# A change to a kernel

A Trainium2 kernel in raw Bass. Each change is traced through the code before it is run; then its result is given, and at the end why.

## The inputs

From the reference program:

~~~python
kernel_name = 'mk_conv_seq_d2_conv_nchw32_r4_3a845d'
~~~

The reference program's inputs, by name, type and shape:

~~~text
x: float32 [16, 32, 32, 32]
L0_conv_g_weight: float32 [512, 512]
L1_conv_mask: float32 [8, 1, 64, 64]
L1_conv_dw_weight: float32 [32, 1, 3, 3]
L1_conv_pw_weight: float32 [32, 32, 1, 1]
~~~

## The kernel

This version passes the check below.

~~~python
import concourse.bass as bass
from concourse import mybir
from contextlib import ExitStack
def build(nc, x, g_weight, dw_weight, pw_weight, out):
    f32 = mybir.dt.float32
    ALU = mybir.AluOpType
    ACT = mybir.ActivationFunctionType
    N, C, H, W = x.shape
    QUADS = 4
    P = QUADS * C
    G = N // QUADS
    K = 8
    HP, WP = H // K, W // K
    BANK = 512
    PAD = 3
    CW = W + 2 * PAD
    AW = W + 2
    TAPS = 3
    SHIFTS = (1, 3)
    DIRS = ((1, 1), (1, 0), (1, -1), (0, 1))
    ND = len(DIRS)
    PLANES = [(s * dy, s * dx) for s in SHIFTS for dy, dx in DIRS]
    NP = len(PLANES)
    SLOT = (0, 1, 0, 2, 1, 0, 2, 1)
    SUM_SLOT = 2
    SLOTS = 3
    S_ROWS = [(max(0, K * h - PAD), min(H, K * (h + 1) - PAD)) for h in [0] + list(range(HP + 1))]
    T = len(S_ROWS)
    S_IMGS = [(0, G // 2), (G // 2, G)] + [(0, G)] * (T - 2)
    PIECES = [(h, g0, g1, w) for h in range(HP) for g0, g1 in (S_IMGS[:2] if h == 0 else [(0, G)])
              for w in range(0, WP, 2)]
    CEN_FOR = [min(len(PIECES), 2 * (t + 1)) for t in range(T)]
    SR = BANK // (G * W)
    LAST = H // SR - 1
    V_ROWS = [(SR * s, SR * (s + 1)) for s in range(LAST)] + [(SR * LAST, H - SR // 2), (H - SR // 2, H)]
    STRIPS = len(V_ROWS)
    AFTER = [min(t for t in range(T) if S_IMGS[t][1] == G and S_ROWS[t][1] >= min(H, r1 + 1)) for _, r1 in V_ROWS]
    UNITS = [(0,), (1, 2), (3, 4), (5,), (6,), (7,), (8,)]
    UNIT_OF = [i for i, strips in enumerate(UNITS) for _ in strips]
    STAGE_OF = [0, 1, 2, 0, 3, 4, 5]
    N_STAGES = 3
    DVE_SUBTRACTS = [(0, 0), (0, 1), (0, 2), (0, 4), (1, 2), (1, 4), (2, 2)]
    MOVE_AFTER = {(0, 1): 2, (0, 3): 3, (0, 7): 4, (1, 2): 5, (1, 6): 6, (2, 0): 7, (2, 2): 8, (2, 4): 9}
    GATE_AFTER = {(3, 4): 0, (4, 3): 1, (5, 2): 2}
    POOL_UNITS = 4
    RESULT_AFTER = [(3, NP - 1), (4, NP - 1)]
    PE_SUMS = range(2, T - 1)
    SUM_BEFORE_STRIP = {0: 2, 3: 3, 5: 4}
    STORE_AFTER = {2: 0, 4: 1, 6: 2}
    N_WINDOWS = 3
    WARM_BEFORE_W, WARM_BEFORE_X = 2, 2
    WARM_BEFORE_SUM = {2: 2}
    WARM_BEFORE_STRIP = {3: 1, 5: 2}
    gw_v = g_weight.rearrange("(o w) i -> o (w i)", w=WP)
    x_v = x.rearrange("n c (h k) x -> (c h) n (k x)", h=HP)
    dw_v = dw_weight.rearrange("(r c) a i j -> r c (a i j)", r=1).to_broadcast([QUADS, C, TAPS * TAPS])
    pw_v = pw_weight.rearrange("o (r c) a b -> o r (c a b)", r=1).to_broadcast([C, QUADS, C])
    out_v = out.rearrange("(g q) c y x -> (q c) g (y x)", q=QUADS)
    with ExitStack() as ctx:
        def sb(name, shape):
            return ctx.enter_context(nc.sbuf_tensor(name, shape, f32))
        def sem(name):
            return ctx.enter_context(nc.semaphore(name))
        IN_WINDOW = QUADS * SR * G * AW
        stage_at = max(N_WINDOWS * IN_WINDOW, N * K * W + WP * C * HP * WP)
        early = sb("early", [P, stage_at + N_STAGES * G * K * W])
        x_sb = early[:, 0:N * K * W].rearrange("p (n f) -> p n f", n=N)
        w_at = N * K * W
        w_sb = early[:, w_at:w_at + WP * C * HP * WP].rearrange("p (m i k) -> p m k i", m=WP, k=WP)
        wt_at = w_at + WP * C * HP * WP
        wT = early[:, wt_at:wt_at + WP * WP * P].rearrange("p (k m o) -> p k m o", k=WP, m=WP)
        wT_h = early[:, wt_at:wt_at + WP * WP * P].rearrange("p (k m c h) -> p k m h c", k=WP, m=WP, h=HP)
        window = [early[:, i * IN_WINDOW:(i + 1) * IN_WINDOW].rearrange("p (q f) -> p q f", q=QUADS)
                  for i in range(N_WINDOWS)]
        stage = [early[:, stage_at + i * G * K * W:stage_at + (i + 1) * G * K * W] for i in range(N_STAGES)]
        stage += [early[:, i * BANK:(i + 1) * BANK] for i in range(max(STAGE_OF) + 1 - N_STAGES)]
        cen = sb("cen", [P, H + 2 * PAD, G, CW])
        att = sb("att", [P, H + 2, G, AW])
        u = [sb(f"u{j}", [P, (H if dy else K) + dy, G, W + abs(dx)]) for j, (dy, dx) in enumerate(PLANES)]
        m1 = sb("m1", [P, G * K * W])
        m3 = sb("m3", [P, G * K * W])
        eye = sb("eye", [P, (2 * WP - 1) * P])
        pw_sb = sb("pw_sb", [C, QUADS, C])
        dw_sb = sb("dw_sb", [P, TAPS * TAPS])
        w_tap = sb("w_tap", [P, TAPS * TAPS, C])
        wc = sb("wc", [P, TAPS, C])
        wc_last = sb("wc_last", [P, TAPS, C])
        slots = ctx.enter_context(nc.psum_tensor("slots", [P, SLOTS * 2 * BANK], f32))
        acc = ctx.enter_context(nc.psum_tensor("acc", [P, 2 * BANK], f32))
        w_loaded = sem("w_loaded")
        x_loaded = [sem("x_loaded_0"), sem("x_loaded_1")]
        taps_loaded = sem("taps_loaded")
        window_loaded = [sem("window_loaded_0"), sem("window_loaded_1")]
        last_window_dve = sem("last_window_dve")
        last_window_act = sem("last_window_act")
        windows_padded = sem("windows_padded")
        wc_padded = sem("wc_padded")
        stored = [sem(f"stored_{i}") for i in range(len(stage))]
        eye_zeroed = sem("eye_zeroed")
        eye_ready = sem("eye_ready")
        cen_padded = sem("cen_padded")
        att_padded = sem("att_padded")
        w_turned = sem("w_turned")
        wT_ready = sem("wT_ready")
        pw_turned = sem("pw_turned")
        w_tap_ready = sem("w_tap_ready")
        wc_loaded = sem("wc_loaded")
        wc_last_ready = sem("wc_last_ready")
        mixed = sem("mixed")
        cen_ready = sem("cen_ready")
        u_ready = sem("u_ready")
        u_ready_dve = sem("u_ready_dve")
        u_copied = sem("u_copied")
        multiplied = sem("multiplied")
        compared = sem("compared")
        m1_summed = sem("m1_summed")
        summed = sem("summed")
        least = sem("least")
        weighed = sem("weighed")
        att_ready = sem("att_ready")
        convolved = sem("convolved")
        sigmoid_ready = sem("sigmoid_ready")
        gate_ready = sem("gate_ready")
        gated_pool = sem("gated_pool")
        gated = sem("gated")
        def pixels(t):
            return (S_IMGS[t][1] - S_IMGS[t][0]) * (S_ROWS[t][1] - S_ROWS[t][0]) * W
        def u_new(j, t):
            dy = PLANES[j][0]
            r0, r1 = S_ROWS[t]
            return (r0 + (dy if r0 else 0), r1 + dy)
        def u_rows(j, r0, r1, col, t):
            base = 0 if PLANES[j][0] else S_ROWS[t][0]
            return u[j][:, r0 - base:r1 - base, slice(*S_IMGS[t]), col:col + W]
        def subtract(eng, j, t):
            dy, dx = PLANES[j]
            r0, r1 = u_new(j, t)
            g = slice(*S_IMGS[t])
            left, wide = PAD + min(0, dx), W + abs(dx)
            base = 0 if dy else S_ROWS[t][0]
            return eng.tensor_tensor(
                u[j][:, r0 - base:r1 - base, g],
                cen[:, PAD + r0:PAD + r1, g, left:left + wide],
                cen[:, PAD + r0 - dy:PAD + r1 - dy, g, left - dx:left - dx + wide], ALU.subtract)
        def here(j, t):
            return u_rows(j, *S_ROWS[t], max(0, -PLANES[j][1]), t)
        def ahead(j, t):
            dy, dx = PLANES[j]
            r0, r1 = S_ROWS[t]
            return u_rows(j, r0 + dy, r1 + dy, max(0, dx), t)
        def packed(ap, t):
            return ap[:, 0:pixels(t)].rearrange("p (y g x) -> p y g x", g=S_IMGS[t][1] - S_IMGS[t][0], x=W)
        def slot(j, t):
            return slots[:, SLOT[j] * 2 * BANK:SLOT[j] * 2 * BANK + pixels(t)]
        def slot_px(j, t):
            return packed(slot(j, t), t)
        def n_compared(j, t):
            return NP * t - 2 * t + (ND - 1) * (j // ND) + j % ND
        def wait_slot(eng, j, t):
            before = [i for i in range(j) if SLOT[i] == SLOT[j]]
            if not before and t == 0:
                eng.wait_ge(w_tap_ready, 1)
                return
            if not before and t - 1 in PE_SUMS and SLOT[j] == SUM_SLOT:
                eng.wait_ge(att_ready, t)
                return
            i, t = (before[-1], t) if before else (max(i for i in range(NP) if SLOT[i] == SLOT[j]), t - 1)
            if i == NP - 1 and t not in PE_SUMS:
                eng.wait_ge(att_ready, t + 1)
            elif i % ND == 0:
                eng.wait_ge(multiplied, NP * t + i + 1)
            else:
                eng.wait_ge(compared, n_compared(i, t))
        def mixed_px(g0, g1, w):
            at = w * G * K * K
            return acc[:, at + g0 * K * K:at + g1 * K * K].rearrange("p (g y x) -> p g y x", g=g1 - g0, x=K)
        def att_px(t):
            r0, r1 = S_ROWS[t]
            return att[:, 1 + r0:1 + r1, slice(*S_IMGS[t]), 1:1 + W]
        def conv_bank(s):
            n = G * (V_ROWS[s][1] - V_ROWS[s][0]) * W
            if s >= LAST:
                return slots[:, 2 * BANK * (s - LAST):2 * BANK * (s - LAST) + n]
            return acc[:, (s + 1) % 2 * BANK:((s + 1) % 2 + 1) * BANK]
        def unit_conv(i):
            return acc[:] if len(UNITS[i]) == 2 else conv_bank(UNITS[i][0])
        def unit_px(ap):
            return ap.rearrange("p (y g x) -> p g y x", g=G, x=W)
        def unit_rows(i):
            return V_ROWS[UNITS[i][0]][0], V_ROWS[UNITS[i][-1]][1]
        def staged(i):
            r0, r1 = unit_rows(i)
            return stage[STAGE_OF[i]][:, 0:G * (r1 - r0) * W].rearrange("p (g y x) -> p g y x", g=G, x=W)
        def cen_rows(i):
            r0, r1 = unit_rows(i)
            return cen[:, PAD + r0:PAD + r1, :, PAD:PAD + W].rearrange("p y g x -> p g y x")
        def result(eng, i):
            eng.wait_ge(gate_ready, i + 1)
            return eng.tensor_tensor(staged(i), staged(i), cen_rows(i), ALU.mult)
        PARTS = QUADS * TAPS
        DVE_LAST, ACT_LAST = range(0, 8), range(8, PARTS)
        def last_part(n, early_rows=False):
            q, dy = divmod(n, TAPS)
            first = SR * LAST + dy
            y0, y1 = max(0, S_ROWS[T - 1][0] + 1 - first), min(SR, H + 1 - first)
            return [(window[2][C * dy:C * (dy + 1), q, G * AW * a:G * AW * b],
                     att[C * q:C * (q + 1), first + a:first + b].rearrange("p y g x -> p (y g x)"))
                    for a, b in ([(0, y0), (y1, SR)] if early_rows else [(y0, y1)]) if b > a]
        def window_source(s, q):
            first = att[C * q:C * (q + 1), SR * s:SR * (s + 1)].rearrange("p y g x -> p (y g x)")
            return bass.AP(tensor=first.tensor, offset=first.offset,
                           ap=[list(first.ap[0]), [G * AW, TAPS], list(first.ap[1])])
        block = ctx.enter_context(nc.Block())
        @block.sync
        def _(sp):
            sp.dma_start(early[:, w_at:wt_at], gw_v).then_inc(w_loaded, 16)
            sp.dma_start(pw_sb[:], pw_v).then_inc(taps_loaded, 16)
            sp.dma_start(dw_sb[:], dw_v).then_inc(taps_loaded, 16)
            for n0 in (0, N // 2):
                sp.dma_start(x_sb[:, n0:n0 + N // 2], x_v[:, n0:n0 + N // 2]).then_inc(x_loaded[n0 // (N // 2)], 16)
            def store(i):
                r0, r1 = unit_rows(i)
                if i < POOL_UNITS:
                    sp.wait_ge(gated_pool, i + 1)
                else:
                    sp.wait_ge(gated, i - POOL_UNITS + 1)
                sp.dma_start(out_v[:, :, r0 * W:r1 * W],
                             stage[STAGE_OF[i]][:, 0:G * (r1 - r0) * W].rearrange("p (g f) -> p g f", g=G)
                             ).then_inc(stored[STAGE_OF[i]], 16)
            sp.wait_ge(w_tap_ready, 1)
            sp.dma_start(wc[0:TAPS * C].rearrange("p i c -> p (i c)"),
                         w_tap[0:C].rearrange("p (d i) c -> p d (i c)", d=TAPS)).then_inc(wc_loaded, 16)
            sp.wait_ge(att_padded, 1)
            sp.wait_ge(mixed, len(PIECES))
            n = N_WINDOWS * IN_WINDOW
            r = -(-n // ((WP - 1) * P))
            sp.dma_start(early[TAPS * C:P, 0:n].rearrange("p (r f) -> p r f", r=r),
                         eye[TAPS * C:P, 0:n // r].rearrange("p (r f) -> p r f", r=1).to_broadcast(
                             [P - TAPS * C, r, n // r])).then_inc(windows_padded, 16)
            for s in range(LAST):
                sp.wait_ge(att_ready, AFTER[s] + 1)
                if s >= 2:
                    sp.wait_ge(convolved, s - 1)
                for q in range(QUADS):
                    sp.dma_start(window[s % 2][0:TAPS * C, q], window_source(s, q)
                                 ).then_inc(window_loaded[s % 2], 16)
                if s in STORE_AFTER:
                    store(STORE_AFTER[s])
            for i in range(len(STORE_AFTER), len(UNITS)):
                store(i)
            for k in range(len(stage)):
                sp.wait_ge(stored[k], 16 * STAGE_OF.count(k))
        @block.gpsimd
        def _(pool):
            nc.gpsimd.memset(eye[:], 0.0).then_inc(eye_zeroed, 1)
            pool.wait_ge(eye_zeroed, 1)
            mid = eye[:, (WP - 1) * P:WP * P]
            nc.gpsimd.affine_select(out=mid, in_=mid, compare_op=ALU.not_equal, fill=1.0, base=0,
                                    pattern=[[-1, P]], channel_multiplier=1).then_inc(eye_ready, 1)
            for edge in (att[:, 0], att[:, H + 1], att[:, 1:H + 1, :, 0], att[:, 1:H + 1, :, W + 1]):
                last = nc.gpsimd.memset(edge, 0.0)
            last.then_inc(att_padded, 1)
            pool.wait_ge(cen_padded, 1)
            for t in range(T):
                pool.wait_ge(cen_ready, CEN_FOR[t])
                for j in range(NP):
                    if (t, j) in DVE_SUBTRACTS:
                        continue
                    if PLANES[j][0] == 0 and t >= 1:
                        pool.wait_ge(multiplied, NP * (t - 1) + j + 1)
                    subtract(nc.gpsimd, j, t).then_inc(u_ready, 1)
                    if (t, j) in RESULT_AFTER:
                        result(pool, RESULT_AFTER.index((t, j))).then_inc(gated_pool, 1)
            for i in range(len(RESULT_AFTER), POOL_UNITS):
                result(pool, i).then_inc(gated_pool, 1)
        @block.scalar
        def _(act):
            def move_mixed(i):
                h, g0, g1, w0 = PIECES[i]
                if i == 0:
                    act.wait_ge(cen_padded, 1)
                act.wait_ge(mixed, i + 1)
                for w in (w0, w0 + 1):
                    last = nc.scalar.activation(
                        cen[:, PAD + K * h:PAD + K * (h + 1), g0:g1, PAD + K * w:PAD + K * (w + 1)].rearrange(
                            "p y g x -> p g y x"), mixed_px(g0, g1, w), ACT.Copy)
                last.then_inc(cen_ready, 1)
            def copy_ahead(j, t):
                n_dve = len([p for p in DVE_SUBTRACTS if p <= (t, j)])
                if (t, j) in DVE_SUBTRACTS:
                    act.wait_ge(u_ready_dve, n_dve)
                else:
                    act.wait_ge(u_ready, NP * t + j + 1 - n_dve)
                wait_slot(act, j, t)
                nc.scalar.activation(slot_px(j, t), ahead(j, t), ACT.Copy).then_inc(u_copied, 1)
            def gate(i):
                at = unit_conv(i)
                act.wait_ge(convolved, UNITS[i][-1] + 1)
                nc.scalar.activation(at, at, ACT.Sigmoid).then_inc(sigmoid_ready, 1)
                act.wait_ge(sigmoid_ready, i + 1)
                if STAGE_OF[i] in STAGE_OF[:i]:
                    act.wait_ge(stored[STAGE_OF[i]], 16 * STAGE_OF[:i].count(STAGE_OF[i]))
                nc.scalar.activation(staged(i), unit_px(at), ACT.Copy, bias=1.0).then_inc(gate_ready, 1)
            act.wait_ge(eye_zeroed, 1)
            for weights in (wc, wc_last):
                last = nc.scalar.activation(weights[TAPS * C:P].rearrange("p i c -> p (i c)"),
                                            eye[TAPS * C:P, 0:TAPS * C], ACT.Copy)
            last.then_inc(wc_padded, 1)
            move_mixed(0)
            move_mixed(1)
            for t in range(T):
                for j in range(NP):
                    copy_ahead(j, t)
                    if (t, j) in MOVE_AFTER:
                        move_mixed(MOVE_AFTER[t, j])
                    if (t, j) in GATE_AFTER:
                        gate(GATE_AFTER[t, j])
            act.wait_ge(att_ready, T - 1)
            for n in range(PARTS):
                for dst, src in last_part(n, early_rows=True):
                    nc.scalar.activation(dst, src, ACT.Copy)
            act.wait_ge(att_ready, T)
            for n in ACT_LAST:
                for dst, src in last_part(n):
                    last = nc.scalar.activation(dst, src, ACT.Copy)
            last.then_inc(last_window_act, 1)
            for i in range(len(GATE_AFTER), len(UNITS)):
                gate(i)
        @block.vector
        def _(dve):
            for edge in (cen[:, 0:PAD], cen[:, PAD + H:],
                         cen[:, PAD:PAD + H, :, 0:PAD], cen[:, PAD:PAD + H, :, PAD + W:]):
                last = nc.vector.memset(edge, 0.0)
            last.then_inc(cen_padded, 1)
            dve.wait_ge(eye_ready, 1)
            for k in range(WP):
                dve.wait_ge(w_turned, k + 1)
                nc.vector.tensor_tensor(
                    wT[:, k].rearrange("p m o -> p (m o)"), slots[:, k * BANK:(k + 1) * BANK],
                    eye[:, (WP - 1 - k) * P:(2 * WP - 1 - k) * P], ALU.add).then_inc(wT_ready, 1)
            dve.wait_ge(taps_loaded, 32)
            dve.wait_ge(pw_turned, 1)
            pwT = slots[:, 4 * BANK:4 * BANK + C]
            nc.vector.scalar_tensor_tensor(
                w_tap[:], pwT.rearrange("p (r c) -> p r c", r=1).to_broadcast([P, TAPS * TAPS, C]), -0.5,
                dw_sb[:].rearrange("p (k r) -> p k r", r=1).to_broadcast([P, TAPS * TAPS, C]),
                ALU.mult, ALU.mult).then_inc(w_tap_ready, 1)
            dve.wait_ge(w_tap_ready, 1)
            for i in range(TAPS):
                last = nc.vector.tensor_copy(wc_last[C * i:C * (i + 1)], w_tap[C * i:C * (i + 1), TAPS * i:TAPS * (i + 1)])
            last.then_inc(wc_last_ready, 1)
            def multiply(j, t):
                dve.wait_ge(u_copied, NP * t + j + 1)
                if j % ND == 0:
                    m = (m1, m3)[j // ND]
                    if j == 0 and t - 1 in PE_SUMS:
                        dve.wait_ge(m1_summed, t - PE_SUMS[0])
                        dve.wait_ge(least, t - PE_SUMS[0])
                    nc.vector.tensor_tensor(packed(m, t), slot_px(j, t), here(j, t),
                                            ALU.mult).then_inc(multiplied, 1)
                else:
                    nc.vector.tensor_tensor(slot_px(j, t), slot_px(j, t), here(j, t),
                                            ALU.mult).then_inc(multiplied, 1)
            def compare(j, t):
                n = pixels(t)
                m = (m1, m3)[j // ND]
                dve.wait_ge(multiplied, NP * t + j + 1)
                if j % ND > 1:
                    dve.wait_ge(compared, n_compared(j, t) - 1)
                dst = slot(j, t) if j == NP - 1 and t not in PE_SUMS else m[:, 0:n]
                nc.vector.tensor_tensor(dst, slot(j, t), m[:, 0:n], ALU.max).then_inc(compared, 1)
            def finish(t):
                dve.wait_ge(least, t - PE_SUMS[0] + 1)
                dve.wait_ge(summed, t - PE_SUMS[0] + 1)
                at = slots[:, SUM_SLOT * 2 * BANK:(SUM_SLOT + 1) * 2 * BANK]
                nc.vector.scalar_tensor_tensor(att_px(t), att_px(t), 2.0, packed(at, t),
                                               ALU.mult, ALU.add).then_inc(att_ready, 1)
            dve.wait_ge(cen_ready, CEN_FOR[0])
            for j in range(2):
                subtract(nc.vector, j, 0).then_inc(u_ready_dve, 1)
            n_weighed = 0
            for t in range(T):
                for what, j in (("m", 0), ("m", 1), ("finish", t - 1), ("x", 1), ("m", 2), ("m", 3), ("x", 2),
                                ("m", 4), ("x", 3), ("m", 5), ("m", 6), ("x", 5), ("m", 7), ("x", 6), ("x", 7)):
                    if what == "m":
                        if (t, j + 2) in DVE_SUBTRACTS:
                            dve.wait_ge(cen_ready, CEN_FOR[t])
                            subtract(nc.vector, j + 2, t).then_inc(u_ready_dve, 1)
                        multiply(j, t)
                    elif what == "x":
                        compare(j, t)
                    elif t - 1 in PE_SUMS:
                        finish(t - 1)
                n = pixels(t)
                dve.wait_ge(compared, n_compared(NP - 1, t))
                if t in PE_SUMS:
                    nc.vector.tensor_tensor(att_px(t), packed(m1, t), packed(m3, t), ALU.min).then_inc(least, 1)
                    continue
                nc.vector.scalar_tensor_tensor(m3[:, 0:n], m1[:, 0:n], 3.0, slot(NP - 1, t), ALU.mult,
                                               ALU.add).then_inc(weighed, 1)
                nc.vector.scalar_tensor_tensor(slot(NP - 1, t), slot(NP - 1, t), 3.0, m1[:, 0:n], ALU.mult,
                                               ALU.add).then_inc(weighed, 1)
                n_weighed += 2
                dve.wait_ge(weighed, n_weighed)
                nc.vector.tensor_tensor(att_px(t), slot_px(NP - 1, t), packed(m3, t), ALU.min).then_inc(att_ready, 1)
            for n in DVE_LAST:
                if n == DVE_LAST[0]:
                    dve.wait_ge(att_ready, T)
                for dst, src in last_part(n):
                    last = nc.vector.tensor_copy(dst, src)
            last.then_inc(last_window_dve, 1)
            for i in range(POOL_UNITS, len(UNITS)):
                result(dve, i).then_inc(gated, 1)
        @block.tensor
        def _(pe):
            pe.wait_ge(eye_ready, 1)
            def warm(n, at):
                for _ in range(n):
                    nc.tensor.matmul(at, eye[:, 0:P], eye[:, 0:BANK], start=True, stop=True)
            warm(WARM_BEFORE_W, acc[:, 0:BANK])
            pe.wait_ge(w_loaded, 16)
            ident = eye[:, (WP - 1) * P:WP * P]
            for k in range(WP):
                for m in range(WP):
                    at = (k * WP + m) * P
                    last = nc.tensor.transpose(slots[:, at:at + P], w_sb[:, m, k], ident)
                last.then_inc(w_turned, 1)
            pe.wait_ge(taps_loaded, 32)
            nc.tensor.transpose(slots[:, 4 * BANK:4 * BANK + C],
                                pw_sb[:].rearrange("p i c -> p (i c)"), ident[0:C, 0:C]).then_inc(pw_turned, 1)
            warm(WARM_BEFORE_X, acc[:, 0:BANK])
            pe.wait_ge(wT_ready, WP)
            x_q = early[:, 0:N * K * W].rearrange("p (g q k w j) -> p q w g k j", g=G, q=QUADS, k=K, w=WP)
            for i, (h, g0, g1, w0) in enumerate(PIECES):
                pe.wait_ge(x_loaded[0 if g1 <= G // 2 else 1], 16)
                if g0 == 0 and g1 == G:
                    pe.wait_ge(x_loaded[0], 16)
                if i >= 2:
                    pe.wait_ge(cen_ready, i - 1)
                for w in (w0, w0 + 1):
                    for k in range(WP):
                        for q in range(QUADS):
                            at = w * G * K * K
                            last = nc.tensor.matmul(
                                acc[C * q:C * (q + 1), at + g0 * K * K:at + g1 * K * K],
                                wT_h[:, k, w, h], x_q[:, q, k, g0:g1],
                                start=k == 0, stop=k == WP - 1)
                last.then_inc(mixed, 1)
            pe.wait_ge(cen_ready, len(PIECES))
            def add_maxima(t):
                n = pixels(t)
                banks = [(b, min(n, b + BANK)) for b in range(0, n, BANK)]
                if t in WARM_BEFORE_SUM:
                    pe.wait_ge(multiplied, NP * t + NP - 2)
                    warm(WARM_BEFORE_SUM[t], conv_bank(0))
                pe.wait_ge(compared, n_compared(max(i for i in range(NP) if SLOT[i] == SUM_SLOT), t))
                for m in (m1, m3):
                    if m is m3:
                        pe.wait_ge(compared, n_compared(NP - 1, t))
                    for b0, b1 in banks:
                        last = nc.tensor.matmul(slots[:, SUM_SLOT * 2 * BANK + b0:SUM_SLOT * 2 * BANK + b1], ident,
                                                m[:, b0:b1], start=m is m1, stop=m is m3)
                    last.then_inc(m1_summed if m is m1 else summed, 1)
            def convolve(s):
                if 2 <= s < LAST:
                    pe.wait_ge(gate_ready, UNIT_OF[s - 2] + 1)
                at = conv_bank(s)
                warm(WARM_BEFORE_STRIP.get(s, 0), at)
                if s == 0:
                    pe.wait_ge(wc_padded, 1)
                    pe.wait_ge(wc_loaded, 16)
                    pe.wait_ge(wc_last_ready, 1)
                    pe.wait_ge(windows_padded, 16)
                if s >= LAST:
                    pe.wait_ge(last_window_dve, 1)
                    pe.wait_ge(last_window_act, 1)
                    src_window, weights = window[2], wc_last
                else:
                    pe.wait_ge(window_loaded[s % 2], 16 * QUADS * (s // 2 + 1))
                    src_window, weights = window[s % 2], wc
                r0, r1 = V_ROWS[s]
                y0 = r0 % SR
                for i in range(TAPS):
                    for q in range(QUADS):
                        src = src_window[:, q].rearrange("p (y g x) -> p y g x", g=G, x=AW)
                        last = nc.tensor.matmul(at[C * q:C * (q + 1)], weights[:, i, :],
                                                src[:, y0:y0 + r1 - r0, :, i:i + W],
                                                start=i == 0, stop=i == TAPS - 1)
                last.then_inc(convolved, 1)
            for s in range(STRIPS):
                if s in SUM_BEFORE_STRIP:
                    add_maxima(SUM_BEFORE_STRIP[s])
                convolve(s)
_INS = ['x', 'L0_conv_g_weight', 'L1_conv_dw_weight', 'L1_conv_pw_weight']
_OUTS = [((16, 32, 32, 32), 'float32')]
def kernel(**inputs):
    import numpy as _np
    import concourse.bacc as _bacc
    from concourse import mybir as _mybir
    from concourse.bass_utils import run_bass_kernel_spmd as _run
    nc = _bacc.Bacc("TRN2", target_bir_lowering=False, num_devices=1)
    arrays, args = {}, []
    for name in _INS:
        a = _np.ascontiguousarray(inputs[name])
        arrays[f"in_{name}_dram"] = a
        args.append(nc.dram_tensor(f"in_{name}_dram", a.shape, _mybir.dt.from_np(a.dtype), kind="ExternalInput").ap())
    for i, (shape, dtype) in enumerate(_OUTS):
        dt = _mybir.dt.from_np(_np.dtype(dtype))
        args.append(nc.dram_tensor(f"out_{i}_dram", shape, dt, kind="ExternalOutput").ap())
    build(nc, *args)
    r = _run(nc, [arrays], core_ids=[0])
    return r.results[0]["out_0_dram"]
~~~

## The check

Each version is built for the chip and then run in the instruction-level simulator with its race detector on. The run must end, and the outputs must be finite and agree with the reference within bounds. A version can fail by a data race, a semaphore race, a deadlock, NaN or inf, wrong values, a read of memory that it has not written, or a refusal by the build. The simulator fills memory that was never written with NaN and refuses most reads of bytes that still belong to an earlier tile. The race detector takes semaphore waits and drains, with what follows from them, as order. Queue order serves between TensorE's matmuls and transposes, except in the row-tile case below; on another engine it does not order a compute instruction's write after an earlier compute instruction's read, whatever the distance. It also counts as data races, when nothing orders them, two engines on one PSUM bank and 32-partition quadrant, reads included; two matmuls from different row tiles of one tiling mode into one bank and quadrant; and two Pool instructions in which different Q7 cores both read or both write the same 16 partitions, the cores being counted from each operand's start partition. A wait on an engine's compute instruction covers its earlier compute instructions. Most reads of SBUF or PSUM bytes last written under another tensor's name are refused, padding included.

## Change 1, to the kernel above

~~~diff
--- before.py
+++ after.py
@@ -21,8 +21,8 @@
     ND = len(DIRS)
     PLANES = [(s * dy, s * dx) for s in SHIFTS for dy, dx in DIRS]
     NP = len(PLANES)
-    SLOT = (0, 1, 0, 2, 1, 0, 2, 1)
-    SUM_SLOT = 2
+    SLOT = (0, 0, 1, 2, 0, 1, 0, 2)
+    SUM_SLOT = 1
     SLOTS = 3
     S_ROWS = [(max(0, K * h - PAD), min(H, K * (h + 1) - PAD)) for h in [0] + list(range(HP + 1))]
     T = len(S_ROWS)
@@ -77,7 +77,7 @@
         cen = sb("cen", [P, H + 2 * PAD, G, CW])
         att = sb("att", [P, H + 2, G, AW])
         u = [sb(f"u{j}", [P, (H if dy else K) + dy, G, W + abs(dx)]) for j, (dy, dx) in enumerate(PLANES)]
-        m1 = sb("m1", [P, G * K * W])
+        m1 = [sb(f"m1_{i}", [P, G * K * W]) for i in range(2)]
         m3 = sb("m3", [P, G * K * W])
         eye = sb("eye", [P, (2 * WP - 1) * P])
         pw_sb = sb("pw_sb", [C, QUADS, C])
@@ -113,9 +113,9 @@
         u_copied = sem("u_copied")
         multiplied = sem("multiplied")
         compared = sem("compared")
-        m1_summed = sem("m1_summed")
         summed = sem("summed")
         least = sem("least")
+        m3_kept = sem("m3_kept")
         weighed = sem("weighed")
         att_ready = sem("att_ready")
         convolved = sem("convolved")
@@ -167,6 +167,8 @@
             i, t = (before[-1], t) if before else (max(i for i in range(NP) if SLOT[i] == SLOT[j]), t - 1)
             if i == NP - 1 and t not in PE_SUMS:
                 eng.wait_ge(att_ready, t + 1)
+            elif i == NP - 1:
+                eng.wait_ge(least, t - PE_SUMS[0] + 1)
             elif i % ND == 0:
                 eng.wait_ge(multiplied, NP * t + i + 1)
             else:
@@ -293,6 +295,9 @@
                     act.wait_ge(u_ready, NP * t + j + 1 - n_dve)
                 wait_slot(act, j, t)
                 nc.scalar.activation(slot_px(j, t), ahead(j, t), ACT.Copy).then_inc(u_copied, 1)
+            def keep_m3(t):
+                act.wait_ge(compared, n_compared(NP - 1, t))
+                nc.scalar.activation(m3[:, 0:pixels(t)], slot(NP - 1, t), ACT.Copy).then_inc(m3_kept, 1)
             def gate(i):
                 at = unit_conv(i)
                 act.wait_ge(convolved, UNITS[i][-1] + 1)
@@ -311,6 +316,8 @@
             for t in range(T):
                 for j in range(NP):
                     copy_ahead(j, t)
+                    if j == 0 and t - 1 in PE_SUMS:
+                        keep_m3(t - 1)
                     if (t, j) in MOVE_AFTER:
                         move_mixed(MOVE_AFTER[t, j])
                     if (t, j) in GATE_AFTER:
@@ -352,10 +359,7 @@
             def multiply(j, t):
                 dve.wait_ge(u_copied, NP * t + j + 1)
                 if j % ND == 0:
-                    m = (m1, m3)[j // ND]
-                    if j == 0 and t - 1 in PE_SUMS:
-                        dve.wait_ge(m1_summed, t - PE_SUMS[0])
-                        dve.wait_ge(least, t - PE_SUMS[0])
+                    m = (m1[t % 2], m3)[j // ND]
                     nc.vector.tensor_tensor(packed(m, t), slot_px(j, t), here(j, t),
                                             ALU.mult).then_inc(multiplied, 1)
                 else:
@@ -363,12 +367,16 @@
                                             ALU.mult).then_inc(multiplied, 1)
             def compare(j, t):
                 n = pixels(t)
-                m = (m1, m3)[j // ND]
+                m = (m1[t % 2], m3)[j // ND]
                 dve.wait_ge(multiplied, NP * t + j + 1)
                 if j % ND > 1:
                     dve.wait_ge(compared, n_compared(j, t) - 1)
-                dst = slot(j, t) if j == NP - 1 and t not in PE_SUMS else m[:, 0:n]
+                dst = slot(j, t) if j == NP - 1 else m[:, 0:n]
                 nc.vector.tensor_tensor(dst, slot(j, t), m[:, 0:n], ALU.max).then_inc(compared, 1)
+            def take_least(t):
+                dve.wait_ge(m3_kept, t - PE_SUMS[0] + 1)
+                dve.wait_ge(compared, n_compared(NP - 1, t))
+                nc.vector.tensor_tensor(att_px(t), packed(m1[t % 2], t), slot_px(NP - 1, t), ALU.min).then_inc(least, 1)
             def finish(t):
                 dve.wait_ge(least, t - PE_SUMS[0] + 1)
                 dve.wait_ge(summed, t - PE_SUMS[0] + 1)
@@ -380,8 +388,9 @@
                 subtract(nc.vector, j, 0).then_inc(u_ready_dve, 1)
             n_weighed = 0
             for t in range(T):
-                for what, j in (("m", 0), ("m", 1), ("finish", t - 1), ("x", 1), ("m", 2), ("m", 3), ("x", 2),
-                                ("m", 4), ("x", 3), ("m", 5), ("m", 6), ("x", 5), ("m", 7), ("x", 6), ("x", 7)):
+                for what, j in (("m", 0), ("least", t - 1), ("m", 1), ("finish", t - 1), ("x", 1), ("m", 2), ("m", 3),
+                                ("x", 2), ("m", 4), ("x", 3), ("m", 5), ("m", 6), ("x", 5), ("m", 7), ("x", 6),
+                                ("x", 7)):
                     if what == "m":
                         if (t, j + 2) in DVE_SUBTRACTS:
                             dve.wait_ge(cen_ready, CEN_FOR[t])
@@ -390,15 +399,14 @@
                     elif what == "x":
                         compare(j, t)
                     elif t - 1 in PE_SUMS:
-                        finish(t - 1)
+                        (take_least if what == "least" else finish)(t - 1)
+                if t in PE_SUMS:
+                    continue
                 n = pixels(t)
                 dve.wait_ge(compared, n_compared(NP - 1, t))
-                if t in PE_SUMS:
-                    nc.vector.tensor_tensor(att_px(t), packed(m1, t), packed(m3, t), ALU.min).then_inc(least, 1)
-                    continue
-                nc.vector.scalar_tensor_tensor(m3[:, 0:n], m1[:, 0:n], 3.0, slot(NP - 1, t), ALU.mult,
+                nc.vector.scalar_tensor_tensor(m3[:, 0:n], m1[t % 2][:, 0:n], 3.0, slot(NP - 1, t), ALU.mult,
                                                ALU.add).then_inc(weighed, 1)
-                nc.vector.scalar_tensor_tensor(slot(NP - 1, t), slot(NP - 1, t), 3.0, m1[:, 0:n], ALU.mult,
+                nc.vector.scalar_tensor_tensor(slot(NP - 1, t), slot(NP - 1, t), 3.0, m1[t % 2][:, 0:n], ALU.mult,
                                                ALU.add).then_inc(weighed, 1)
                 n_weighed += 2
                 dve.wait_ge(weighed, n_weighed)
@@ -454,13 +462,13 @@
                     pe.wait_ge(multiplied, NP * t + NP - 2)
                     warm(WARM_BEFORE_SUM[t], conv_bank(0))
                 pe.wait_ge(compared, n_compared(max(i for i in range(NP) if SLOT[i] == SUM_SLOT), t))
-                for m in (m1, m3):
+                for m in (m1[t % 2], m3):
                     if m is m3:
-                        pe.wait_ge(compared, n_compared(NP - 1, t))
+                        pe.wait_ge(m3_kept, t - PE_SUMS[0] + 1)
                     for b0, b1 in banks:
                         last = nc.tensor.matmul(slots[:, SUM_SLOT * 2 * BANK + b0:SUM_SLOT * 2 * BANK + b1], ident,
-                                                m[:, b0:b1], start=m is m1, stop=m is m3)
-                    last.then_inc(m1_summed if m is m1 else summed, 1)
+                                                m[:, b0:b1], start=m is not m3, stop=m is m3)
+                last.then_inc(summed, 1)
             def convolve(s):
                 if 2 <= s < LAST:
                     pe.wait_ge(gate_ready, UNIT_OF[s - 2] + 1)
~~~

### Trace

1. The hunks, in order.
 - `SLOT` becomes (0,0,1,2,0,1,0,2) and `SUM_SLOT` 1: PSUM slots of two banks each.
 - `m1` becomes two SBUF tensors, each `[P, G*K*W]` f32.
 - Semaphore `m1_summed` goes and `m3_kept` comes.
 - `wait_slot` gains a `least` branch for plane 7 of summed stages.
 - ACT gains `keep_m3(t-1)` after `copy_ahead(0,t)`, PSUM slot 2 to `m3`.
 - `multiply` and `compare` use `m1[t % 2]`; the old `m1_summed`/`least` waits go; compare 7 always writes its slot.
 - `take_least` replaces the end-of-stage min and runs in the next stage.
 - PE sums read `m1[t % 2]` and wait `m3_kept` for `m3`; only `summed` is incremented.

2. Constants. H=W=32, G=4, K=8, P=128. `S_ROWS` = (0,5),(0,5),(5,13),(13,21),(21,29),(29,32); T=6. Pixels are 320, 320, 1024, 1024, 1024, 384. `PE_SUMS` = 2,3,4. `n_compared(j,t)` = 6t + 3(j//4) + j%4, and the compare order 1,2,3,5,6,7 gives counts 6t+1..6t+6. The counts agree.

3. Slot reuse by ACT. Slot 0 holds planes 0,1,4,6. Copy 1 waits `multiplied` 8t+1; copy 4 waits compare 1; copy 6 waits `multiplied` 8t+5; the next copy 0 waits compare 6. Slot 1 holds 2 and 5: copy 5 waits compare 2, and the next copy 2 waits compare 5 or, after a summed stage, `att_ready` t. Slot 2 holds 3 and 7: copy 7 waits compare 3. Every previous reader is covered. At t=0 the first use of each slot waits `w_tap_ready`, which follows the read of pwT in bank 4 and, earlier on DVE, the wT adds.

4. Could ACT's copy 3 at t=3 overwrite slot 2 while `keep_m3(2)` or `take_least(2)` reads it? The new branch waits `least` ≥ 2-2+1 = 1. `take_least` first runs `dve.wait_ge(m3_kept, 1)`, so the chain covers both reads. The two engines also never read slot 2 together. For t=1, 2 the wait is `att_ready` t, which follows the min that read slot 2. Closed.

5. `m3`. `keep_m3(2)` waits `compared` 18, compare 7, the last DVE reader of `m3`. PE reads `m3` after `m3_kept` 1. `multiply(4,3)` overwrites `m3` after `finish(2)` waited `summed` 1 on DVE. At t=1 or 2 the overwrite waits `u_copied` for copy 4, and copy 3 ahead of it waited `att_ready`. Ordered.

6. `m1`, without the removed waits. t=4 writes `m1[0]`, last read by PE and `take_least` for t=2; `finish(2)` in t=3 waited both `summed` 1 and `least` 1. t=5 and `m1[1]` follow `finish(3)` likewise. t=2 and t=3 follow the `weighed` waits of t=0 and t=1. Double buffering replaces the removed waits.

7. PE sum. `add_maxima(2)` waits compare 5 of t=2 (count 16), the last use of slot 1, and `m1[0]` was finished at compare 3. It writes banks 2 and 3 with `start` on the first round and adds `m3` in the second. Compares 6 and 7 use slots 0 and 2. Copy 2 of t=3 waits `att_ready` 3, from `finish(2)`. `start=m is not m3` gives the right flags, and `last` carries one increment per stage. Value: 2·min(m1,m3)+m1+m3 is the smaller of 3m1+m3 and m1+3m3, as needed.

8. Does the earlier `att_ready` wait at copy 2 form a cycle with the gates? Copy 2 at t=5 waits `att_ready` 5, which needs `add_maxima(4)`, placed before strip 5. PE must first pass strips 3 and 4, which need `gate_ready` 2; gate(1) stands at (4,3). Gate(2) at (5,2) is needed only by strip 5. At t=4, `finish(3)` needs `add_maxima(3)`, after strip 2, which needs gate(0) at (3,4). Copy 0 and `keep_m3(t-1)` need only earlier DVE work, and DVE issues `m` 0 before waiting `m3_kept`. SP's store(0) waits Pool's result after (3,7), which needs no later stage. No cycle.

9. Strips 7 and 8 use banks 0 and 2, and bank 2 is now the sum slot. Both wait for the last windows, hence `att_ready` 6. Operands: `take_least` reads one SBUF and one PSUM tensor, all starting at partition 0; ACT reads PSUM and writes SBUF. Legal by the Trainium skill's PSUM page.

10. Does the second `m1` fit? Bytes per partition:
 - `early`: stage_at = max(3·2176, 6144) = 6528, plus 3·1024 = 9600 floats = 38400.
 - `cen`: 38·4·38·4 = 23104. `att`: 34·4·34·4 = 18496.
 - `u`: 4356+4224+4356+1056+4900+4480+4900+1120 = 29392 floats = 117568.
 - old `m1` and `m3`: 8192. `eye`: 3584.
 - `pw_sb` 512, `dw_sb` 36, `w_tap` 1152, `wc` and `wc_last` 768.
 Running total: 38400, 61504, 80000, 197568, 205760, 209344, 209856, 209892, 211044, 211812.

11. The Trainium skill's SBUF page gives 224 KiB active less 16 KiB of DMA-descriptor scratch, about 208 KiB usable: 229376 - 16384 = 212992. The old kernel fits with 1180 bytes left, consistent with its passing. The new tensor adds 4·8·32·4 = 4096, giving 215908, which is 2916 over. No tensor was shrunk, and all are held by one `ExitStack`, so none is released before `m1_1` and `m3` are allocated. Small tensors also occupy their bytes on all partitions, so nothing is recovered there. Padding could only enlarge the total.

12. Weighing. The ordering, values and progress all close in steps 3 to 9. The space sum does not: the allocation exceeds the usable partition on every schedule, before anything runs. The forecast is a refusal by the build for lack of SBUF space; the remaining doubt is whether the scratch reserve is exactly 16 KiB here.

Verdict before the run: the build refuses it (chance of passing: 9 in 100).

### Result

The version was refused by the build.

~~~text
AssertionError: ran out of SBUF while allocating tensor eye (dt.float32[128, 896]); need 3584B, have 2912B (base=226432, top=229344)
  line 518, in kernel: build(nc, *args)
  line 82, in build: eye = sb("eye", [P, (2 * WP - 1) * P])
  line 61, in sb: return ctx.enter_context(nc.sbuf_tensor(name, shape, f32))
~~~

## Trying a fix

Step 11 found this overflow: `m1_1` takes 4096 bytes, so `eye`, needing 3584, meets 2912 between base 226432 and top 229344. The repair places the second buffer in `u[0]` rows dead after stage 2, and uses it only for stages 3 and 5.

~~~diff
--- before.py
+++ after.py
@@ -78,5 +78,6 @@
         att = sb("att", [P, H + 2, G, AW])
         u = [sb(f"u{j}", [P, (H if dy else K) + dy, G, W + abs(dx)]) for j, (dy, dx) in enumerate(PLANES)]
-        m1 = [sb(f"m1_{i}", [P, G * K * W]) for i in range(2)]
+        m1_pair = (sb("m1", [P, G * K * W]), u[0][:, 0:K].rearrange("p y g x -> p (y g x)"))
+        m1 = [m1_pair[t % 2 if t > PE_SUMS[0] else 0] for t in range(T)]
         m3 = sb("m3", [P, G * K * W])
         eye = sb("eye", [P, (2 * WP - 1) * P])
@@ -360,5 +361,5 @@
                 dve.wait_ge(u_copied, NP * t + j + 1)
                 if j % ND == 0:
-                    m = (m1[t % 2], m3)[j // ND]
+                    m = (m1[t], m3)[j // ND]
                     nc.vector.tensor_tensor(packed(m, t), slot_px(j, t), here(j, t),
                                             ALU.mult).then_inc(multiplied, 1)
@@ -368,5 +369,5 @@
             def compare(j, t):
                 n = pixels(t)
-                m = (m1[t % 2], m3)[j // ND]
+                m = (m1[t], m3)[j // ND]
                 dve.wait_ge(multiplied, NP * t + j + 1)
                 if j % ND > 1:
@@ -377,5 +378,5 @@
                 dve.wait_ge(m3_kept, t - PE_SUMS[0] + 1)
                 dve.wait_ge(compared, n_compared(NP - 1, t))
-                nc.vector.tensor_tensor(att_px(t), packed(m1[t % 2], t), slot_px(NP - 1, t), ALU.min).then_inc(least, 1)
+                nc.vector.tensor_tensor(att_px(t), packed(m1[t], t), slot_px(NP - 1, t), ALU.min).then_inc(least, 1)
             def finish(t):
                 dve.wait_ge(least, t - PE_SUMS[0] + 1)
@@ -405,7 +406,7 @@
                 n = pixels(t)
                 dve.wait_ge(compared, n_compared(NP - 1, t))
-                nc.vector.scalar_tensor_tensor(m3[:, 0:n], m1[t % 2][:, 0:n], 3.0, slot(NP - 1, t), ALU.mult,
+                nc.vector.scalar_tensor_tensor(m3[:, 0:n], m1[t][:, 0:n], 3.0, slot(NP - 1, t), ALU.mult,
                                                ALU.add).then_inc(weighed, 1)
-                nc.vector.scalar_tensor_tensor(slot(NP - 1, t), slot(NP - 1, t), 3.0, m1[t % 2][:, 0:n], ALU.mult,
+                nc.vector.scalar_tensor_tensor(slot(NP - 1, t), slot(NP - 1, t), 3.0, m1[t][:, 0:n], ALU.mult,
                                                ALU.add).then_inc(weighed, 1)
                 n_weighed += 2
@@ -463,5 +464,5 @@
                     warm(WARM_BEFORE_SUM[t], conv_bank(0))
                 pe.wait_ge(compared, n_compared(max(i for i in range(NP) if SLOT[i] == SUM_SLOT), t))
-                for m in (m1[t % 2], m3):
+                for m in (m1[t], m3):
                     if m is m3:
                         pe.wait_ge(m3_kept, t - PE_SUMS[0] + 1)
~~~

SBUF returns to the total that passed. Eight rows of `u[0]` give 1056 floats for 1024. From stage 3 on, `u[0]` is read only from row 13 and written only from row 14. Before `multiply(0, 3)`, `u_copied` covers ACT's old reads and `compare(7, 2)` waited for DVE's. Stages 0 to 2 share `m1` behind the `weighed` waits; `finish(3)` frees the alias for stage 5. The remaining risk is a race that the build error hid. Chance of passing: 88 in 100.

The patched version passed the check.

The pass confirms that the space suffices and that the shared rows raise no race; the patched version was not run on a chip. It cures the shortage and keeps double buffering where stages 3 to 5 need it, with no added wait. "read only from row 13 and written only from row 14" holds for plane 0; the alias itself reads and writes rows 0 to 7. By the same count the first eight rows of `u[4]`, also dead after stage 2, would serve too, though no run here tried them.

## Why change 1 failed

The deciding rule is the allocator's limit on bytes per partition; the Trainium skill's SBUF page gives the 224 KiB less 16 KiB behind most of it. All tensors live in one `ExitStack`, so their sizes add up whatever the schedule. Before the change a single `m1`, reused behind the waits on `m1_summed` and `least`, kept the sum below that limit.

On a chip. The build refuses this version, so no program exists and nothing reaches a chip.

The trace in hindsight. Steps 10 and 11 decided it, but step 11 is false in its margins. "fits with 1180 bytes left" should be at most 956, and "2916 over" at least 3140, because the message's room is 229344 - 16576 = 212768, not 212992. The unrounded sums of step 10 recount exactly. The doubt of step 12 cannot save the kernel: the message shows 192 bytes more at the bottom, in reserve or rounding, and 32 fewer at the top, both against it.

Step 8 has two slips that leave its conclusion standing. Gate(2) is needed by strip 6 as well as strip 5, since both wait for `gate_ready` 3, and copy 0 of stages 3 to 5 also waits for Pool's subtract through `u_ready`, not only for DVE work.

The refused version never ran. The patched version's pass supports the slots, waits and values of steps 3 to 8, though with the second buffer elsewhere and used for stages 3 and 5 alone.

To carry over. When a change adds or enlarges an SBUF tensor, add the bytes per partition of every tensor held at the same time and compare the sum with 224 KiB less the 16 KiB scratch. Allow a little for reserve and rounding: here the room was 224 bytes less than that.
